# A change to a kernel

A Trainium2 kernel in Tile for eight cores. Each change is traced through the code before it is run; then its result is given, and at the end why.

## The inputs

From the reference program:

~~~python
kernel_name = 'mk_decoder_postln_d1_seqx_r4_ecc4c3'
~~~

The reference program's inputs, by name, type and shape, before any split over the cores:

~~~text
x: bfloat16 [32, 256, 256]
ctx_1024: bfloat16 [32, 120, 256]
fside_1xSxS2_0: bfloat16 [1, 256, 120]
L0_attn_Wq: bfloat16 [256, 256]
L0_attn_Wk: bfloat16 [16, 256]
L0_attn_Wv: bfloat16 [16, 256]
L0_xattn_W1: bfloat16 [256, 256]
L0_xattn_b1: bfloat16 [256]
L0_xattn_W2: bfloat16 [256, 256]
L0_xattn_b2: bfloat16 [256]
L0_ffn_Wg: bfloat16 [8, 256]
L0_ffn_W1: bfloat16 [8, 1024, 256]
L0_ffn_b1: bfloat16 [8, 1024]
L0_ffn_Wo: bfloat16 [256, 512]
L0_ffn_bo: bfloat16 [256]
~~~

## The kernel

This version passes the check below. Lines that stand in the diff are not repeated here, as marked.

~~~python
import concourse.bass as bass
import concourse.tile as tile
from concourse import mybir
BF = mybir.dt.bfloat16
F32 = mybir.dt.float32
ALU = mybir.AluOpType
# ... lines 7 to 15 stand in the diff
        "x": (MESH, None, None),
        "ctx_1024": (MESH, None, None),
        "L0_ffn_W1": (MESH, None, None),
        "L0_ffn_b1": (MESH, None),
    }
def kernel(tc, ins, outs):
    nc = tc.nc
    x, ctxd, fside = ins["x"], ins["ctx_1024"], ins["fside_1xSxS2_0"]
    out = outs[0]
    from contextlib import ExitStack
    with ExitStack() as es:
        cp = es.enter_context(tc.sbuf_pool(name="cp", bufs=1))
# ... lines 28 to 34 stand in the diff
            nc.sync.dma_start(out=x_n[b][:], in_=x[b].rearrange("(t p) d -> p t d", p=128))
        wq_n = cp.tile([128, 2, 256], BF, name="wq_n")
        nc.scalar.dma_start(out=wq_n[:], in_=ins["L0_attn_Wq"].rearrange("(t p) d -> p t d", p=128))
        wkv_n = cp.tile([32, 256], BF, name="wkv_n")
        nc.scalar.dma_start(out=wkv_n[0:16, :], in_=ins["L0_attn_Wk"][:, :])
        nc.scalar.dma_start(out=wkv_n[16:32, :], in_=ins["L0_attn_Wv"][:, :])
        w1x = cp.tile([128, 2, 256], BF, name="w1x")
        nc.sync.dma_start(out=w1x[:], in_=ins["L0_xattn_W1"].rearrange("(t p) d -> p t d", p=128))
        w2x = cp.tile([128, 2, 256], BF, name="w2x")
        nc.sync.dma_start(out=w2x[:], in_=ins["L0_xattn_W2"].rearrange("(t p) d -> p t d", p=128))
        ctx_n = cp.tile([120, 4, 256], BF, name="ctx_n")
        nc.sync.dma_start(out=ctx_n[:], in_=ctxd.rearrange("b j d -> j b d"))
        fs = cp.tile([128, 2, 120], BF, name="fs")
        nc.sync.dma_start(out=fs[:], in_=fside[0].rearrange("(t p) j -> p t j", p=128))
        w1f = cp.tile([128, 8, 256], BF, name="w1f")
        nc.sync.dma_start(out=w1f[:], in_=ins["L0_ffn_W1"][0].rearrange("(k p) d -> p k d", p=128))
        wo_n = cp.tile([128, 2, 512], BF, name="wo_n")
        nc.sync.dma_start(out=wo_n[:], in_=ins["L0_ffn_Wo"].rearrange("(t p) d -> p t d", p=128))
        wg_n = cp.tile([8, 256], BF, name="wg_n")
        nc.sync.dma_start(out=wg_n[:], in_=ins["L0_ffn_Wg"][:, :])
        b1x = cp.tile([128, 2], BF, name="b1x")
        b2x = cp.tile([128, 2], BF, name="b2x")
        with nc.allow_non_contiguous_dma(reason="bias columns"):
            nc.sync.dma_start(out=b1x[:], in_=ins["L0_xattn_b1"].rearrange("(t p) -> p t", p=128))
            nc.sync.dma_start(out=b2x[:], in_=ins["L0_xattn_b2"].rearrange("(t p) -> p t", p=128))
        bo_b = cp.tile([128, 256], BF, name="bo_b")
        nc.sync.dma_start(out=bo_b[:], in_=ins["L0_ffn_bo"][:].partition_broadcast(128))
        idf = cp.tile([128, 128], F32, name="idf")
        nc.gpsimd.memset(idf[:], 0.0)
        nc.gpsimd.affine_select(out=idf[:], in_=idf[:], pattern=[[-1, 128]], compare_op=ALU.not_equal,
                                fill=1.0, base=0, channel_multiplier=1)
        ident = cp.tile([128, 128], BF, name="ident")
        nc.vector.tensor_copy(ident[:], idf[:])
        negh = cp.tile([128, 8], F32, name="negh")
        nc.gpsimd.memset(negh[:], -0.5)
        upper = cp.tile([128, 128], BF, name="upper")
        nc.gpsimd.memset(upper[:], 1.0)
        nc.gpsimd.affine_select(out=upper[:], in_=upper[:], pattern=[[1, 128]], compare_op=ALU.is_gt,
                                fill=0.0, base=0, channel_multiplier=-1)
        ones = cp.tile([128, 128], BF, name="ones")
        nc.gpsimd.memset(ones[:], 1.0)
        one8 = cp.tile([128, 8], F32, name="one8")
        nc.gpsimd.memset(one8[:], 1.0)
# ... lines 78 to 92 stand in the diff
        p = pm.tile([128, 2, 256], BF, name="p_t", tag="m")
        for kt in range(2):
            for mt in range(2):
                T(p[:, kt, mt * 128:(mt + 1) * 128], wq_n[:, mt, kt * 128:(kt + 1) * 128])
        nc.scalar.copy(wqT[:], p[:])
        wvT = cp.tile([128, 2, 16], BF, name="wvT")
        wkz = cp.tile([128, 2, 2, 4, 32], BF, name="wkz")
        nc.vector.memset(wkz[:], 0.0)
        p = pm.tile([128, 2, 32], BF, name="p_t", tag="m")
        for kt in range(2):
            T(p[:, kt, :], wkv_n[:, kt * 128:(kt + 1) * 128])
        nc.vector.tensor_copy(wvT[:], p[:, :, 16:32])
        for e in range(2):
            for kt in range(2):
                nc.vector.tensor_copy(wkz[:, kt, e, :, 16 * e:16 * e + 16],
                                      p[:, kt, 0:16].unsqueeze(1).to_broadcast([128, 4, 16]))
        xT = [cp.tile([128, 2, 256], BF, name=f"xT{b}") for b in range(4)]
        qT = [cp.tile([128, 2, 256], BF, name=f"qT{b}") for b in range(4)]
        kT = [cp.tile([128, 2, 256], BF, name=f"kT{b}") for b in range(4)]
        va = [cp.tile([128, 2, 17], BF, name=f"va{b}") for b in range(4)]
        def qkv(b):
            p = pm.tile([128, 2, 256], BF, name="p_t", tag="m")
            for kt in range(2):
# ... lines 116 to 127 stand in the diff
                    nc.tensor.matmul(p[:, e, :], wkz[:, kt, e].rearrange("p a b -> p (a b)"), xT[b][:, kt, :],
# ... lines 129 to 156 stand in the diff
                for kt in range(2):
                    s = pbig.tile([128, 4, 256], F32, name="s", tag="big")
                    for e in range(2):
                        for gi in range(2):
                            r = 32 * (g0 + gi)
                            nc.tensor.matmul(s[:, 2 * gi + e, :],
                                             kT[b][r:r + 32, e, kt * 128:(kt + 1) * 128],
                                             qT[b][r:r + 32, mt, :], start=True, stop=True)
# ... lines 165 to 182 stand in the diff
        def xprep():
            w2T = cp.tile([128, 2, 256], BF, name="w2T")
            p = pm.tile([128, 2, 256], BF, name="p_t", tag="m")
            for kt in range(2):
# ... lines 187 to 192 stand in the diff
                for m in range(2):
# ... lines 194 to 199 stand in the diff
                for m in range(2):
# ... lines 201 to 206 stand in the diff
                for m in range(2):
                    nc.tensor.matmul(p[:, ot:ot + 1], w2T[:, m, ot * 128:(ot + 1) * 128], b1x[:, m:m + 1],
                                     start=m == 0, stop=m == 1)
# ... lines 210 to 221 stand in the diff
                for kt in range(2):
# ... lines 223 to 234 stand in the diff
                                 start=ot == 0, stop=ot == 1)
            for t in range(2):
                nc.vector.scalar_tensor_tensor(mb[:, :, t, :], p[:], 1.0 / 16,
                                               fs[:, t, :].unsqueeze(1).to_broadcast([128, 4, 120]),
                                               ALU.mult, ALU.add)
        wall = cp.tile([128, 8, 2048], BF, name="wall")
        wgT = cp.tile([128, 2, 8], BF, name="wgT")
# ... lines 242 to 268 stand in the diff
                    T(p[:, k, t * 128:(t + 1) * 128], wo_n[:, t, k * 128:(k + 1) * 128])
            nc.vector.tensor_copy(woT[:], p[:])
        def transpose_tokens(dst, src):
            p = pm.tile([128, 2, 256], BF, name="p_t", tag="m")
            for kt in range(2):
# ... lines 274 to 282 stand in the diff
            p = pm.tile([128, 2, 120], F32, name="p_t", tag="m")
            for t in range(2):
# ... lines 285 to 290 stand in the diff
            nc.vector.tensor_reduce(nm[:], s2[:], axis=AX.X, op=ALU.max, negate=True)
            P2 = wp.tile([128, 2, 120], BF, name="P2")
            sm = sp.tile([128, 2], F32, name="sm")
# ... lines 294 to 299 stand in the diff
            for t in range(2):
# ... lines 301 to 329 stand in the diff
            for t in range(2):
# ... lines 331 to 336 stand in the diff
            nc.vector.tensor_tensor(oh[:], iota8[:].unsqueeze(1).to_broadcast([128, 2 * TG, 8]),
                                    fi[:].rearrange("p k t -> p (k t)").unsqueeze(2).to_broadcast([128, 2 * TG, 8]),
                                    ALU.is_equal)
            ohs = wp.tile([128, TG, 8], BF, name="ohs")
            nc.vector.tensor_tensor(ohs[:], oh[:, 0:TG, :], oh[:, TG:2 * TG, :], ALU.add)
            p = pm.tile([128, TG + 1, 8], F32, name="p_t", tag="m")
            nc.tensor.matmul(p[:, 0:TG, :].rearrange("p a b -> p (a b)"), upper[:],
                             ohs[:].rearrange("p a b -> p (a b)"),
                             start=True, stop=False, skip_group_check=True)
            for t in range(TG):
# ... lines 347 to 355 stand in the diff
            nc.vector.tensor_tensor(base[:], inc[:], cnt[:], ALU.subtract)
            slot = sp.tile([128, TG, 8], F32, name="slot")
            nc.vector.tensor_tensor(slot[:], p[:, 0:TG, :], base[:].unsqueeze(1).to_broadcast([128, TG, 8]), ALU.add)
            pr = sp.tile([128, 2, TG, 8], F32, name="pr")
            nc.vector.tensor_tensor(pr[:], oh[:].rearrange("p (k t) e -> p k t e", k=2),
                                    slot[:].unsqueeze(1).to_broadcast([128, 2, TG, 8]), ALU.mult)
# ... lines 362 to 374 stand in the diff
            nc.scalar.activation(eg[:], d[:], ACTF.Exp)
            zs = sp.tile([128, TG], F32, name="zs")
            nc.vector.tensor_reduce(zs[:], eg[:], axis=AX.X, op=ALU.add)
            us = sp.tile([128, TG], F32, name="us")
            nc.vector.tensor_tensor(us[:], eg[:, :, 0], eg[:, :, 1], ALU.add)
            dn = sp.tile([128, TG], F32, name="dn")
            nc.vector.scalar_tensor_tensor(dn[:], zs[:], 1e-9, us[:], ALU.mult, ALU.add)
            rd = sp.tile([128, TG], F32, name="rd")
            nc.vector.reciprocal(rd[:], dn[:])
            nc.vector.scalar_tensor_tensor(wts[g][:], eg[:, :, 0:2], 0.5, rd[:].unsqueeze(2).to_broadcast([128, TG, 2]),
# ... lines 385 to 411 stand in the diff
                                      reason="all scatters land first")
        wflat = wall[:].rearrange("p e f -> p (e f)")
        def expert(g, v):
            p = pm.tile([128, 2, 128], BF, name="p_t", tag="m")
# ... lines 416 to 461 stand in the diff
                inc = cc.remote_dma_broadcast_einops(every[b][:], res[b][:].rearrange("p a b -> p (a b)"),
                                                     remote_sem=recv, repeat="R p f -> S p R f")
                cc.wait_inc(recv, inc, acquire=[every[b][:]])
            for t in range(2):
# ... lines 466 to 500 stand in the diff
~~~

## The check

Each version is built for the chip and then run in the instruction-level simulator with its race detector on. The run must end, and the outputs must be finite and agree with the reference within bounds. A version can fail by a data race, a semaphore race, a deadlock, NaN or inf, wrong values, a read of memory that it has not written, or a refusal by the build. The simulator fills memory that was never written with NaN and refuses most reads of bytes that still belong to an earlier tile. Tile gives a tile its slot at its first write; tiles of one tag take their slots in the order in which the code first writes them, while other ready work may be reordered; a deadlock over slots is found when the kernel is built.

## Change 1, to the kernel above

~~~diff
--- before.py
+++ after.py
@@ -7,9 +7,10 @@
 ACTF = mybir.ActivationFunctionType
 AX = mybir.AxisListType
 ALL = [list(range(8))]
-TG = 4
-NH = 4 * TG + 8
-NV = NH // 2
+GROUPS = [[0, 1], [2, 3]]
+TGS = [2 * len(bs) for bs in GROUPS]
+NVS = [2 * t + 7 for t in TGS]
+GOF = {b: (g, 2 * i) for g, bs in enumerate(GROUPS) for i, b in enumerate(bs)}
 MESH = ("core_a", "core_b", "hbm")
 def input_shard_spec():
     return {
@@ -28,7 +29,7 @@
         wp = es.enter_context(tc.sbuf_pool(name="wp", bufs=2))
         sp = es.enter_context(tc.sbuf_pool(name="sp", bufs=4))
         pbig = es.enter_context(tc.psum_pool(name="pbig", bufs=2))
-        po = es.enter_context(tc.psum_pool(name="po", bufs=2))
+        po = es.enter_context(tc.psum_pool(name="po", bufs=1))
         pm = es.enter_context(tc.psum_pool(name="pm", bufs=2))
         x_n = [cp.tile([128, 2, 256], BF, name=f"x_n{b}") for b in range(4)]
         for b in range(4):
@@ -78,15 +79,14 @@
         iota8 = cp.tile([128, 8], F32, name="iota8")
         nc.gpsimd.iota(iota8[:], pattern=[[1, 8]], base=0, channel_multiplier=0,
                        allow_small_or_imprecise_dtypes=True)
-        iota64 = cp.tile([1, NH], F32, name="iota64")
-        nc.gpsimd.iota(iota64[:], pattern=[[64, NH]], base=0, channel_multiplier=0,
+        iotat = cp.tile([1, max(NVS)], F32, name="iotat")
+        nc.gpsimd.iota(iotat[:], pattern=[[128, max(NVS)]], base=0, channel_multiplier=0,
                        allow_small_or_imprecise_dtypes=True)
-        xg = [cp.tile([128, NV, 256], BF, name=f"xg{g}") for g in range(2)]
+        xg = [cp.tile([128, NVS[g], 256], BF, name=f"xg{g}") for g in range(2)]
         nc.gpsimd.memset(xg[1][:], 0.0)
-        Xs = [nc.dram_tensor(f"Xs{g}", [NV * 128, 256], BF).ap() for g in range(2)]
-        Ys = [nc.dram_tensor(f"Ys{g}", [NV * 128, 256], BF).ap() for g in range(2)]
-        for g in range(2):
-            nc.sync.dma_start(out=Xs[g].rearrange("(p v) d -> p (v d)", p=128), in_=xg[1][:].rearrange("p v d -> p (v d)"))
+        Xs = [nc.dram_tensor(f"Xs{g}", [NVS[g] * 128, 256], BF).ap() for g in range(2)]
+        Ys = [nc.dram_tensor(f"Ys{g}", [NVS[g] * 128, 512], BF).ap() for g in range(2)]
+        xg = [cp.tile([128, NVS[g], 256], BF, name=f"xg{g}") for g in range(2)]
         def T(dst, src):
             nc.tensor.transpose(dst, src, ident[0:src.shape[0], 0:src.shape[0]])
         wqT = cp.tile([128, 2, 256], BF, name="wqT")
@@ -116,12 +116,14 @@
                 for t in range(2):
                     T(p[:, kt, t * 128:(t + 1) * 128], x_n[b][:, t, kt * 128:(kt + 1) * 128])
             nc.vector.tensor_copy(xT[b][:], p[:])
+            yield
             p = pm.tile([128, 2, 256], F32, name="p_t", tag="m")
             for mt in range(2):
                 for kt in range(2):
                     nc.tensor.matmul(p[:, mt, :], wqT[:, kt, mt * 128:(mt + 1) * 128], xT[b][:, kt, :],
                                      start=kt == 0, stop=kt == 1)
             nc.scalar.copy(qT[b][:], p[:])
+            yield
             p = pm.tile([128, 2, 256], F32, name="p_t", tag="m")
             for e in range(2):
                 for kt in range(2):
@@ -129,28 +131,41 @@
                                      start=kt == 0, stop=kt == 1)
             nc.vector.tensor_copy(kT[b][:], p[:])
             nc.vector.memset(va[b][:, :, 16:17], 1.0)
+            yield
             p = pm.tile([128, 2, 16], F32, name="p_t", tag="m")
             for t in range(2):
                 for kt in range(2):
                     nc.tensor.matmul(p[:, t, :], xT[b][:, kt, t * 128:(t + 1) * 128], wvT[:, kt, :],
                                      start=kt == 0, stop=kt == 1)
             nc.vector.tensor_copy(va[b][:, :, 0:16], p[:])
-        def ln(z, outp):
+        def ln(z, outp, last=None):
             st = sp.tile([128, 2, 6], F32, name="st")
             mv = sp.tile([128, 2, 2], F32, name="mv")
             for t in range(2):
                 nc.vector.bn_stats(st[:, t, :], z[:, t, :])
                 nc.vector.bn_aggr(mv[:, t, :], st[:, t, :])
+            rs = sp.tile([128, 2], F32, name="rs")
             ve = sp.tile([128, 2], F32, name="ve")
-            nc.gpsimd.tensor_scalar(ve[:], mv[:, :, 1], 1e-5, None, ALU.add)
-            rs = sp.tile([128, 2], F32, name="rs")
+            nc.vector.tensor_scalar(ve[:], mv[:, :, 1], 1e-5, None, ALU.add)
             nc.gpsimd.tensor_tensor(rs[:], ve[:], negh[:, 0:2], ALU.pow)
-            for t in range(2):
-                nc.vector.tensor_scalar(outp[:, t, :], z[:, t, :], mv[:, t, 0:1], rs[:, t:t + 1],
+            n = 256 if last is None else 255
+            for t in range(2):
+                nc.vector.tensor_scalar(outp[:, t, 0:n], z[:, t, 0:n], mv[:, t, 0:1], rs[:, t:t + 1],
                                         ALU.subtract, ALU.mult)
+            if last is not None:
+                for t in range(2):
+                    nc.gpsimd.tensor_scalar(last[:, t:t + 1], z[:, t, 255:256], mv[:, t, 0:1], rs[:, t:t + 1],
+                                            ALU.subtract, ALU.mult)
         x1 = [cp.tile([128, 2, 256], BF, name=f"x1_{b}") for b in range(4)]
         def attention(b):
-            o = [po.tile([128, 16, 17], F32, name="o", tag="o") for t in range(2)]
+            o = [po.tile([128, 16, 17], F32, name=f"o{t}", tag=f"o{t}") for t in range(2)]
+            def pv(hg, Ps):
+                for hh in range(4):
+                    for t in range(2):
+                        for kt in range(2):
+                            nc.tensor.matmul(o[t][:, hg * 4 + hh, :], Ps[kt][:, hh, t * 128:(t + 1) * 128],
+                                             va[b][:, kt, :], start=kt == 0, stop=kt == 1)
+            prev = None
             for hg in range(4):
                 mt, g0 = hg // 2, 2 * (hg % 2)
                 Ps = []
@@ -165,18 +180,21 @@
                     P = wp.tile([128, 4, 256], BF, name="P", bufs=4)
                     nc.scalar.activation(P[:], s[:], ACTF.Exp, scale=0.25)
                     Ps.append(P)
-                for hh in range(4):
-                    for t in range(2):
-                        for kt in range(2):
-                            nc.tensor.matmul(o[t][:, hg * 4 + hh, :], Ps[kt][:, hh, t * 128:(t + 1) * 128],
-                                             va[b][:, kt, :], start=kt == 0, stop=kt == 1)
+                    yield
+                if prev is not None:
+                    pv(hg - 1, prev)
+                prev = Ps
+            yield
+            pv(3, prev)
+            yield
             z = wp.tile([128, 2, 256], F32, name="z1")
             for t in range(2):
                 r = sp.tile([128, 16], F32, name="r16")
                 nc.vector.reciprocal(r[:], o[t][:, :, 16])
                 nc.vector.tensor_tensor(z[:, t, :].rearrange("p (h d) -> p h d", d=16), o[t][:, :, 0:16],
                                         r[:].unsqueeze(2).to_broadcast([128, 16, 16]), ALU.mult)
-            nc.gpsimd.tensor_tensor(z[:], z[:], x_n[b][:], ALU.add)
+                nc.gpsimd.tensor_tensor(z[:, t, :], z[:, t, :], x_n[b][:, t, :], ALU.add)
+            yield
             ln(z, x1[b])
         G = cp.tile([128, 2, 480], BF, name="G")
         mb = cp.tile([128, 4, 2, 120], F32, name="mb")
@@ -187,6 +205,7 @@
                 for mt in range(2):
                     T(p[:, kt, mt * 128:(mt + 1) * 128], w2x[:, mt, kt * 128:(kt + 1) * 128])
             nc.vector.tensor_copy(w2T[:], p[:])
+            yield
             wcT = cp.tile([128, 2, 256], BF, name="wcT")
             p = pm.tile([128, 2, 256], F32, name="p_t", tag="m")
             for it in range(2):
@@ -194,6 +213,7 @@
                     nc.tensor.matmul(p[:, it, :], w1x[:, m, it * 128:(it + 1) * 128], w2T[:, m, :],
                                      start=m == 0, stop=m == 1)
             nc.vector.tensor_copy(wcT[:], p[:])
+            yield
             wc = cp.tile([128, 2, 256], BF, name="wc")
             p = pm.tile([128, 2, 256], F32, name="p_t", tag="m")
             for ot in range(2):
@@ -201,6 +221,7 @@
                     nc.tensor.matmul(p[:, ot, :], w2T[:, m, ot * 128:(ot + 1) * 128], w1x[:, m, :],
                                      start=m == 0, stop=m == 1)
             nc.vector.tensor_copy(wc[:], p[:])
+            yield
             bc = cp.tile([128, 2], F32, name="bc")
             p = pm.tile([128, 2], F32, name="p_t", tag="m")
             for ot in range(2):
@@ -210,12 +231,14 @@
             nc.vector.tensor_tensor(bc[:], p[:], b2x[:], ALU.add)
             bcr = cp.tile([128, 2, 128], BF, name="bcr")
             nc.vector.tensor_copy(bcr[:], bc[:].unsqueeze(2).to_broadcast([128, 2, 128]))
+            yield
             ctxT = cp.tile([128, 2, 480], BF, name="ctxT")
             for kt in range(2):
                 p = pm.tile([128, 480], BF, name="p_t", tag="m")
                 for b in range(4):
                     T(p[:, b * 120:(b + 1) * 120], ctx_n[:, b, kt * 128:(kt + 1) * 128])
                 nc.vector.tensor_copy(ctxT[:, kt, :], p[:])
+            yield
             kpT = cp.tile([128, 2, 480], BF, name="kpT")
             for ot in range(2):
                 p = pm.tile([128, 480], F32, name="p_t", tag="m")
@@ -223,12 +246,14 @@
                     nc.tensor.matmul(p[:], wcT[:, kt, ot * 128:(ot + 1) * 128], ctxT[:, kt, :],
                                      start=kt == 0, stop=kt == 1)
                 nc.vector.tensor_scalar(kpT[:, ot, :], p[:], bc[:, ot:ot + 1], None, ALU.add)
+            yield
             for it in range(2):
                 p = pm.tile([128, 480], F32, name="p_t", tag="m")
                 for ot in range(2):
                     nc.tensor.matmul(p[:], wc[:, ot, it * 128:(it + 1) * 128], kpT[:, ot, :],
                                      start=ot == 0, stop=ot == 1)
                 nc.vector.tensor_scalar(G[:, it, :], p[:], 1.0 / 16, None, ALU.mult)
+            yield
             p = pm.tile([128, 4, 120], F32, name="p_t", tag="m")
             for ot in range(2):
                 nc.tensor.matmul(p[:].rearrange("p b j -> p (b j)"), bcr[:, ot, :], kpT[:, ot, :],
@@ -242,27 +267,28 @@
         woT = cp.tile([128, 4, 256], BF, name="woT")
         def fprep():
             w1c = cp.tile([128, 8, 256], BF, name="w1c")
-            for k in range(8):
-                nc.vector.tensor_tensor(w1c[:, k, :], w1f[:, k, :], w1f[:, k, 255:256].to_broadcast([128, 256]),
-                                        ALU.subtract)
+            nc.gpsimd.tensor_tensor(w1c[:], w1f[:], w1f[:, :, 255:256].to_broadcast([128, 8, 256]), ALU.subtract)
             mine = cp.tile([128, 2, 1024], BF, name="mine")
             for kt in range(2):
                 p = pm.tile([128, 8, 128], BF, name="p_t", tag="m")
                 for k in range(8):
                     T(p[:, k, :], w1c[:, k, kt * 128:(kt + 1) * 128])
                 nc.vector.tensor_copy(mine[:, kt, :], p[:].rearrange("p a b -> p (a b)"))
+                yield
             nc.sync.dma_start(out=mine[127:128, 1, :], in_=ins["L0_ffn_b1"][:, :])
             with tc.collective(replica_groups=ALL, shared_outs=[wall[:]], sems=1) as cc:
                 (recv,) = cc.sems
                 inc = cc.remote_dma_broadcast_einops(wall[:], mine[:].rearrange("p a b -> p (a b)"),
                                                      remote_sem=recv, repeat="R p f -> S p R f")
                 cc.wait_inc(recv, inc, acquire=[wall[:]])
+            yield
             wgc = cp.tile([8, 256], BF, name="wgc")
             nc.vector.tensor_tensor(wgc[:], wg_n[:], wg_n[:, 255:256].to_broadcast([8, 256]), ALU.subtract)
             p = pm.tile([128, 2, 8], BF, name="p_t", tag="m")
             for kt in range(2):
                 T(p[:, kt, :], wgc[:, kt * 128:(kt + 1) * 128])
             nc.vector.tensor_copy(wgT[:], p[:])
+            yield
             p = pm.tile([128, 4, 256], BF, name="p_t", tag="m")
             for k in range(4):
                 for t in range(2):
@@ -274,9 +300,10 @@
                 for t in range(2):
                     T(p[:, kt, t * 128:(t + 1) * 128], src[:, t, kt * 128:(kt + 1) * 128])
             nc.vector.tensor_copy(dst[:], p[:])
-        x2 = [cp.tile([128, 2, 256], BF, name=f"x2_{b}") for b in range(4)]
-        xs = [cp.tile([128, 2, 256], BF, name=f"xs_{b}") for b in range(4)]
-        xsT = [cp.tile([128, 2, 256], BF, name=f"xsT_{b}") for b in range(4)]
+        xs = [cp.tile([128, 2, 256], BF, name=f"xs{b}") for b in range(4)]
+        l255 = [cp.tile([128, 2], F32, name=f"l255_{b}") for b in range(4)]
+        for b in range(4):
+            nc.gpsimd.memset(xs[b][:, :, 255:256], 1.0)
         def xattn(b):
             x1T = wp.tile([128, 2, 256], BF, name="x1T")
             transpose_tokens(x1T, x1[b])
@@ -285,6 +312,7 @@
                 for kt in range(2):
                     nc.tensor.matmul(p[:, t, :], x1T[:, kt, t * 128:(t + 1) * 128],
                                      G[:, kt, b * 120:(b + 1) * 120], start=kt == 0, stop=kt == 1)
+            yield
             s2 = wp.tile([128, 2, 120], F32, name="s2")
             nc.vector.tensor_tensor(s2[:], p[:], mb[:, b], ALU.add)
             nm = sp.tile([128, 2], F32, name="nm")
@@ -294,6 +322,7 @@
             for t in range(2):
                 nc.scalar.activation(P2[:, t, :], s2[:, t, :], ACTF.Exp, bias=nm[:, t:t + 1],
                                      accum_out=sm[:, t:t + 1])
+            yield
             rm = sp.tile([128, 2], F32, name="rm")
             nc.vector.reciprocal(rm[:], sm[:])
             pt = pm.tile([120, 2, 128], BF, name="p_t", tag="m")
@@ -301,29 +330,33 @@
                 T(pt[:, t, :], P2[:, t, :])
             P2T = wp.tile([120, 2, 128], BF, name="P2T")
             nc.vector.tensor_copy(P2T[:], pt[:])
+            yield
             p = pm.tile([128, 2, 256], F32, name="p_t", tag="m")
             for t in range(2):
                 nc.tensor.matmul(p[:, t, :], P2T[:, t, :], ctx_n[:, b, :], start=True, stop=True)
+            yield
             z = wp.tile([128, 2, 256], F32, name="z2")
             for t in range(2):
                 nc.vector.scalar_tensor_tensor(z[:, t, :], p[:, t, :], rm[:, t:t + 1], x1[b][:, t, :],
                                                ALU.mult, ALU.add)
-            ln(z, x2[b])
-            nc.gpsimd.tensor_copy(xs[b][:, :, 0:255], x2[b][:, :, 0:255])
-            nc.gpsimd.memset(xs[b][:, :, 255:256], 1.0)
-            transpose_tokens(xsT[b], xs[b])
+            xsT = wp.tile([128, 2, 256], BF, name="xsT")
+            ln(z, xs[b], last=l255[b])
+            yield
+            transpose_tokens(xsT, xs[b])
+            yield
+            gate(b, xsT)
         x2b = [cp.tile([128, 2, 256], F32, name=f"x2b{b}") for b in range(4)]
-        m8 = [cp.tile([128, TG, 8], F32, name=f"m8_{g}") for g in range(2)]
-        mi = [cp.tile([128, TG, 8], mybir.dt.uint32, name=f"mi{g}") for g in range(2)]
-        wts = [cp.tile([128, TG, 2], F32, name=f"wts{g}") for g in range(2)]
-        posi = [cp.tile([128, 2, TG], mybir.dt.uint32, name=f"posi{g}") for g in range(2)]
-        emap = [cp.tile([1, NH], mybir.dt.int32, name=f"emap{g}") for g in range(2)]
-        def gate(b):
-            g, t0 = b // 2, 2 * (b % 2)
+        m8 = [cp.tile([128, TGS[g], 8], F32, name=f"m8_{g}") for g in range(2)]
+        mi = [cp.tile([128, TGS[g], 8], mybir.dt.uint32, name=f"mi{g}") for g in range(2)]
+        wts = [cp.tile([128, TGS[g], 2], F32, name=f"wts{g}") for g in range(2)]
+        posi = [cp.tile([128, 2, TGS[g]], mybir.dt.uint32, name=f"posi{g}") for g in range(2)]
+        emap = [cp.tile([1, NVS[g]], mybir.dt.int32, name=f"emap{g}") for g in range(2)]
+        def gate(b, xsT):
+            g, t0 = GOF[b]
             p = pm.tile([128, 2, 8], F32, name="p_t", tag="m")
             for t in range(2):
                 for kt in range(2):
-                    nc.tensor.matmul(p[:, t, :], xsT[b][:, kt, t * 128:(t + 1) * 128], wgT[:, kt, :],
+                    nc.tensor.matmul(p[:, t, :], xsT[:, kt, t * 128:(t + 1) * 128], wgT[:, kt, :],
                                      start=kt == 0, stop=kt == 1)
             lg = sp.tile([128, 2, 8], F32, name="lg")
             nc.vector.tensor_copy(lg[:], p[:])
@@ -331,6 +364,7 @@
                 nc.vector.max(m8[g][:, t0 + t, :], lg[:, t, :])
                 nc.vector.max_index(mi[g][:, t0 + t, :], m8[g][:, t0 + t, :], lg[:, t, :])
         def route(g):
+            TG, NV = TGS[g], NVS[g]
             fi = sp.tile([128, 2, TG], F32, name="fi")
             nc.vector.tensor_copy(fi[:], mi[g][:, :, 0:2].rearrange("p t k -> p k t"))
             oh = wp.tile([128, 2 * TG, 8], BF, name="oh")
@@ -347,9 +381,9 @@
                 nc.tensor.matmul(p[:, t + 1:, :], ones[:], ohs[:, t:t + 1, :].to_broadcast([128, TG - t, 8]),
                                  start=False, stop=t == TG - 1, skip_group_check=True)
             c0 = sp.tile([128, 8], F32, name="c0")
-            nc.vector.tensor_scalar(c0[:], p[:, TG, :], 31.5, 536870912.0, ALU.add, ALU.add)
+            nc.vector.tensor_scalar(c0[:], p[:, TG, :], 63.5, 1073741824.0, ALU.add, ALU.add)
             cnt = sp.tile([128, 8], F32, name="cnt")
-            nc.vector.tensor_scalar(cnt[:], c0[:], -536870912.0, None, ALU.add)
+            nc.vector.tensor_scalar(cnt[:], c0[:], -1073741824.0, None, ALU.add)
             inc = sp.tile([128, 8], F32, name="inc")
             nc.vector.tensor_tensor_scan(inc[:], one8[:], cnt[:], 0.0, ALU.mult, ALU.add)
             base = sp.tile([128, 8], F32, name="base")
@@ -362,13 +396,14 @@
             pf = sp.tile([128, 2, TG], F32, name="pf")
             nc.vector.tensor_reduce(pf[:], pr[:], axis=AX.X, op=ALU.add)
             nc.vector.tensor_copy(posi[g][:], pf[:])
-            ge = sp.tile([1, NH, 8], F32, name="ge")
-            nc.vector.tensor_tensor(ge[:], iota64[:].unsqueeze(2).to_broadcast([1, NH, 8]),
-                                    inc[0:1, :].unsqueeze(1).to_broadcast([1, NH, 8]), ALU.is_ge)
-            ef = sp.tile([1, NH], F32, name="ef")
+            ge = sp.tile([1, NV, 8], F32, name="ge", bufs=2)
+            nc.vector.tensor_tensor(ge[:], iotat[:, 0:NV].unsqueeze(2).to_broadcast([1, NV, 8]),
+                                    inc[0:1, :].unsqueeze(1).to_broadcast([1, NV, 8]), ALU.is_ge)
+            ef = sp.tile([1, NV], F32, name="ef")
             nc.vector.tensor_reduce(ef[:], ge[:], axis=AX.X, op=ALU.add)
             nc.vector.tensor_scalar(emap[g][:], ef[:], 7.0, 2048.0, ALU.min, ALU.mult)
         def weights(g):
+            TG = TGS[g]
             d = sp.tile([128, TG, 8], F32, name="d8")
             nc.vector.tensor_tensor(d[:], m8[g][:], m8[g][:, :, 0:1].to_broadcast([128, TG, 8]), ALU.subtract)
             eg = sp.tile([128, TG, 8], F32, name="eg")
@@ -385,27 +420,30 @@
                                            ALU.mult, ALU.mult)
             sc = sp.tile([128, TG], F32, name="sc")
             nc.vector.tensor_tensor(sc[:], us[:], rd[:], ALU.mult)
-            for bb in range(2):
+            for bb, b in enumerate(GROUPS[g]):
                 for t in range(2):
-                    b = 2 * g + bb
-                    nc.vector.scalar_tensor_tensor(x2b[b][:, t, :], bo_b[:], sc[:, 2 * bb + t:2 * bb + t + 1],
-                                                   x2[b][:, t, :], ALU.mult, ALU.add)
+                    q = sc[:, 2 * bb + t:2 * bb + t + 1]
+                    nc.vector.scalar_tensor_tensor(x2b[b][:, t, 0:255], bo_b[:, 0:255], q, xs[b][:, t, 0:255],
+                                                   ALU.mult, ALU.add)
+                    nc.vector.scalar_tensor_tensor(x2b[b][:, t, 255:256], bo_b[:, 255:256], q, l255[b][:, t:t + 1],
+                                                   ALU.mult, ALU.add)
         def dispatch(g):
+            TG, NV = TGS[g], NVS[g]
             scat = []
             for tt in range(TG):
                 for k in range(2):
                     d = nc.gpsimd.indirect_dma_start(
                         out=Xs[g][:, :],
                         out_offset=bass.IndirectOffsetOnAxis(ap=posi[g][:, k, tt:tt + 1], axis=0),
-                        in_=xs[2 * g + tt // 2][:, tt % 2, :], in_offset=None,
+                        in_=xs[GROUPS[g][tt // 2]][:, tt % 2, :], in_offset=None,
                         bounds_check=NV * 128 - 1, oob_is_err=False)
                     for o in scat:
                         tc.declare_no_dep(d.ins, o, reason="slots of two pairs differ")
                     scat.append(d.ins)
-            n = NV // 3
-            for c in range(3):
-                ld = nc.sync.dma_start(out=xg[g][:, c * n:(c + 1) * n, :],
-                                       in_=Xs[g].rearrange("(v p) d -> p v d", p=128)[:, c * n:(c + 1) * n, :])
+            cuts = [0, NV // 4, NV // 2, NV]
+            for c0, c1 in zip(cuts, cuts[1:]):
+                ld = nc.sync.dma_start(out=xg[g][:, c0:c1, :],
+                                       in_=Xs[g].rearrange("(v p) d -> p v d", p=128)[:, c0:c1, :])
                 for o in scat:
                     tc.add_manual_dep(ld.ins, o.name,
                                       mybir.DependencyInfo(mybir.DependencyClass.Sync, mybir.DependencyReason.DATA),
@@ -416,46 +454,47 @@
             for kt in range(2):
                 T(p[:, kt, :], xg[g][:, v, kt * 128:(kt + 1) * 128])
             xgT = wp.tile([128, 2, 128], BF, name="xgT")
-            nc.vector.tensor_copy(xgT[:], p[:])
-            h = pbig.tile([128, 2, 4, 128], F32, name="h", tag="big")
-            for s in range(2):
-                off = nc.values_load(emap[g][0:1, 2 * v + s:2 * v + s + 1], engines=[mybir.EngineType.PE],
-                                     min_val=0, max_val=7 * 2048,
-                                     skip_runtime_bounds_check_because="the map is clamped to the last expert")
-                for c in (4, 5, 6, 7, 0, 1, 2, 3):
-                    for kt in range(2):
-                        nc.tensor.matmul(h[:, c // 4, c % 4, s * 64:(s + 1) * 64],
-                                         wflat[:, kt * 1024 + c * 128:kt * 1024 + c * 128 + 7 * 2048 + 128][:, bass.ds(off, 128)],
-                                         xgT[:, kt, s * 64:(s + 1) * 64], start=kt == 0, stop=kt == 1)
-            th = wp.tile([128, 4, 128], BF, name="th")
-            nc.scalar.activation(th[:], h[:, 1], ACTF.Tanh, scale=0.5)
-            u = wp.tile([128, 4, 128], BF, name="u")
-            nc.vector.scalar_tensor_tensor(u[:], th[:], 1.0, h[:, 0], ALU.add, ALU.mult)
-            eo = po.tile([128, 256], F32, name="eo", tag="o")
-            for k in range(4):
-                nc.tensor.matmul(eo[:], u[:, k, :], woT[:, k, :], start=k == 0, stop=k == 3)
-            y = wp.tile([128, 256], BF, name="y", bufs=4)
-            nc.scalar.copy(y[:], eo[:])
-            nc.sync.dma_start(out=Ys[g][v * 128:(v + 1) * 128, :], in_=y[:])
+            nc.scalar.copy(xgT[:], p[:])
+            h = pbig.tile([128, 2, 512], F32, name="h", tag="big")
+            off = nc.values_load(emap[g][0:1, v:v + 1], engines=[mybir.EngineType.PE],
+                                 min_val=0, max_val=7 * 2048,
+                                 skip_runtime_bounds_check_because="the map is clamped to the last expert")
+            for c in (1, 0):
+                for kt in range(2):
+                    w0 = kt * 1024 + c * 512
+                    nc.tensor.matmul(h[:, c, :], xgT[:, kt, :],
+                                     wflat[:, w0:w0 + 7 * 2048 + 512][:, bass.ds(off, 512)],
+                                     start=kt == 0, stop=kt == 1)
+            th = wp.tile([128, 512], BF, name="th")
+            nc.scalar.activation(th[:], h[:, 1, :], ACTF.Tanh, scale=0.5)
+            u = wp.tile([128, 512], BF, name="u", bufs=4)
+            nc.vector.scalar_tensor_tensor(u[:], th[:], 1.0, h[:, 0, :], ALU.add, ALU.mult)
+            nc.sync.dma_start(out=Ys[g][v * 128:(v + 1) * 128, :], in_=u[:])
         res = [cp.tile([128, 2, 256], BF, name=f"res{b}") for b in range(4)]
         every = [cp.tile([128, 8, 512], BF, name=f"every{b}") for b in range(4)]
         def combine(b):
-            g = b // 2
+            g, t0 = GOF[b]
             z = wp.tile([128, 2, 256], F32, name="z3")
             for t in range(2):
-                tt = 2 * (b % 2) + t
-                cs = []
+                tt = t0 + t
+                gt = pbig.tile([128, 4, 128], F32, name="gt", tag="big")
                 for k in range(2):
-                    c = wp.tile([128, 256], BF, name="cg", bufs=8)
+                    c = wp.tile([128, 512], BF, name="cg", bufs=4)
                     nc.gpsimd.indirect_dma_start(
                         out=c[:], out_offset=None, in_=Ys[g][:, :],
                         in_offset=bass.IndirectOffsetOnAxis(ap=posi[g][:, k, tt:tt + 1], axis=0),
-                        bounds_check=NV * 128 - 1, oob_is_err=False)
-                    cs.append(c)
-                nc.vector.scalar_tensor_tensor(z[:, t, :], cs[0][:], wts[g][:, tt, 0:1], x2b[b][:, t, :],
-                                               ALU.mult, ALU.add)
-                nc.vector.scalar_tensor_tensor(z[:, t, :], cs[1][:], wts[g][:, tt, 1:2], z[:, t, :],
-                                               ALU.mult, ALU.add)
+                        bounds_check=NVS[g] * 128 - 1, oob_is_err=False)
+                    dg = wp.tile([128, 128], BF, name="dg")
+                    nc.vector.tensor_scalar(dg[:], ident[:], wts[g][:, tt, k:k + 1], None, ALU.mult)
+                    for m in range(4):
+                        nc.tensor.matmul(gt[:, m, :], c[:, m * 128:(m + 1) * 128], dg[:],
+                                         start=(k == 0 and m == 0), stop=k == 1, skip_group_check=True)
+                gts = wp.tile([128, 4, 128], BF, name="gts")
+                nc.scalar.copy(gts[:], gt[:])
+                p = pm.tile([128, 256], F32, name="p_t", tag="m")
+                for k in range(4):
+                    nc.tensor.matmul(p[:], gts[:, k, :], woT[:, k, :], start=k == 0, stop=k == 3)
+                nc.vector.tensor_tensor(z[:, t, :], p[:], x2b[b][:, t, :], ALU.add)
             ln(z, res[b])
             with tc.collective(replica_groups=ALL, shared_outs=[every[b][:]], sems=1) as cc:
                 (recv,) = cc.sems
@@ -466,35 +505,46 @@
                 nc.sync.dma_start(
                     out=out.rearrange("(r b) (t p) d -> b t p r d", b=4, p=128)[b, t],
                     in_=every[b][:, :, t * 256:(t + 1) * 256])
-        qkv(0)
-        fprep()
-        qkv(1)
-        attention(0)
-        xprep()
-        xattn(0)
-        gate(0)
-        qkv(2)
-        attention(1)
-        xattn(1)
-        gate(1)
-        route(0)
-        dispatch(0)
-        qkv(3)
-        attention(2)
-        xattn(2)
-        gate(2)
+        def steps(gen):
+            for _ in gen:
+                yield
+        def run(gen):
+            for _ in gen:
+                pass
+        def chain(*gens):
+            for gen in gens:
+                yield from gen
+        def each(fn, *args):
+            for a in args:
+                fn(*a)
+                yield
+        def weave(main, side, ratio):
+            acc = 0.0
+            for _ in main:
+                acc += ratio
+                while acc >= 1:
+                    acc -= 1
+                    next(side, None)
+            run(side)
+        run(qkv(0))
+        for g in range(2):
+            nc.vector.memset(xg[g][:], 0.0)
+            nc.sync.dma_start(out=Xs[g].rearrange("(p v) d -> p (v d)", p=128),
+                              in_=xg[g][:].rearrange("p v d -> p (v d)"))
+        weave(attention(0), chain(fprep(), qkv(1), xprep()), 1.5)
+        weave(attention(1), chain(xattn(0), qkv(2)), 1)
+        weave(attention(2), chain(xattn(1), each(route, (0,)), each(dispatch, (0,)), qkv(3)), 1)
         weights(0)
-        attention(3)
-        xattn(3)
-        gate(3)
+        weave(attention(3), chain(xattn(2), each(expert, *[(0, v) for v in range(4)])), 1)
+        weave(xattn(3), each(expert, *[(0, v) for v in range(4, 8)]), 0.7)
         route(1)
         dispatch(1)
-        for v in range(NV):
+        for v in range(8, NVS[0]):
             expert(0, v)
         weights(1)
         for b in range(2):
             combine(b)
-        for v in range(NV):
+        for v in range(NVS[1]):
             expert(1, v)
         for b in range(2, 4):
             combine(b)
~~~

### Trace

1. Hunks in order.
   - Constants: TGS=[4,4], NVS=[15,15], GOF.
   - `po` has bufs=1.
   - `iotat` has step 128; `xg` is allocated twice; Xs/Ys are resized.
   - qkv, attention, xprep, fprep and xattn become generators. `o` gets tags o0/o1, and pv lags one head group.
   - `ln` gains `last`; xs and l255 replace x2; xsT moves to `wp`.
   - Routing rounds to 128. dispatch gets new cuts. expert has 512-wide matmuls and stores u. combine weights through `dg` and applies woT.
   - The driver uses `weave`.

2. PSUM. `big` holds at most [128,2,512] F32 = 4 KiB = 2 banks, x2 = 4. o0 and o1 take 16*17*4 = 1088 B, one bank each at bufs=1 = 2. `m` takes one bank, x2 = 2. The total is 8, exactly the PSUM page's bank count.

3. SBUF change per partition.
   - `cp`: xg +3072 if the two lists share tags, x2 -4096, xsT -4096, small tiles about +30.
   - `wp`: xsT +2048, u +2048, y -2048, cg 8*512 to 4*1024 = 0, dg +512, gts +2048.
   - `sp`: ge goes from 4*768 to 2*480, -2112.
   - The net is about -2.5 KiB, so the passing footprint is not exceeded.

4. Does the double `xg` break a slot? Both lists use names xg0/xg1 in a bufs=1 pool, so each name shares one slot. The old xg1 has one accessor, the gpsimd memset. The old xg0 is never written, so it never takes a slot. The new tiles are first written by `nc.vector.memset(xg[g][:], 0.0)`; for xg1 that follows the release of the old tile, which only the old memset holds up. No later instruction names the old tile, so no cycle forms. Odd code, but the bytes read later come from the new tiles.

5. Rounding: count + 63.5 + 2^30, where fp32 spacing is 128. Count 0: 63.5 goes to 0. Count 1: 64.5 goes to 128. Count 128: 191.5 goes to 128. Count 129: 192.5 goes to 256. The capacity question is 1024 pairs over 8 experts: sum ceil(c/128) <= (1024+8*127)/128 = 15.9, so at most 15 = NVS. Posi stays below 1920. Block v compares 128v with inc, and unused trailing blocks clamp to 7. The map is right.

6. Xs is zeroed by `"(p v) d -> p (v d)"`, 128*15 rows, traced before dispatch. Scatters overwrite the used rows. The cuts are 0, 3, 7, 15 and cover every block, with manual dependencies on the scatters. Padding rows are zero, hence h=0 and u=0, with no NaN.

7. Expert. `xgT[:, kt, :]` has K=128 and M=128; the rhs is 512 wide. w0 is 0, 512, 1024 or 1536. The last slice ends at 1536+14336+512 = 16384 = 8*2048, in bounds. `h[:, c, :]` fills exactly one bank, and start/stop over kt encloses one group. c=1 is the old chunks 4..7, the tanh half. `u` takes one PSUM input and one SBUF input, legal on VectorE. All 15 Ys blocks are stored: 0..3, 4..7 and 8..14 for group 0, 0..14 for group 1.

8. Does the single start in combine corrupt `gt`? It is [128,4,128] F32 = 2048 B, one bank. At k=0, m=0 start clears the bank's bits. By the PSUM page of the Trainium skill, a later write without the flag overwrites where bits are clear and adds where they are set. m=1,2,3 at k=0 therefore overwrite; k=1 m=0..3 add. Under Tile, two TensorE instructions in one bank keep queue order, and the same page says PSUM writes land in issue order. The result is sum over k of c_k^T diag(w_k), laid out [hidden, token]. `gts[:, k, :]` as lhsT against `woT[:, k, :]` gives [token,256]. The 0.5 remains in wts. Correct algebra; rounding the weights to bf16 is small.

9. Attention lag. At hg=1, P slots hold two of hg=0 and two of hg=1 = 4 = bufs, then pv(0) frees two. At hg=2 the new pair takes those; pv(1) follows. At hg=3 pv(2), then pv(3). Each kt pair in `o[t]` is consecutive within its bank, so a later start clears bits only of finished groups. `o` is read before the next attention writes it. Score matmuls with gi=0 and gi=1 land in separate banks, so the row-tile collision warning does not apply between those two.

10. Can yields deadlock `m`? xattn holds one `p` across a yield at two places. While it is side work, attention uses only `big` and `o`. With xattn(3) as main, an expert takes the second `m` slot and frees it through `nc.scalar.copy(xgT[:], p[:])` in the same call. Ratio 0.7 gives at most one expert per main step. One slot is always recyclable. qkv, fprep and xprep yield after evacuating.

11. Program order of producers. qkv(1) and xprep are exhausted within the first `weave`, before attention(1) and xattn(0); fprep writes wgT before the first gate. qkv(2) precedes attention(2). Gates 0 and 1 precede route(0), then dispatch(0), then qkv(3), all before attention(3). xattn(2) and xattn(3) precede route(1). `gate` is resolved at call time after its definition. TG and NV are local in route and dispatch, TG also in weights.

12. Column 255: xs[..255] is 1.0 from the gpsimd memset, and ln writes only 0:255. The true value goes to l255 by a gpsimd tensor_scalar on SBUF operands, read by `weights`. For x1 and res, n=256, so every byte is written. The broadcast subtract in fprep is [128,8,1] to [128,8,256] in SBUF, legal for GpSimd. b1 still overwrites mine[127,1,:] after both copies.

13. Weighing: no step found a fault. The riskiest new access is the four-region accumulation in `gt`, closed by `start=(k == 0 and m == 0)` with the whole tile in one bank. The residual doubt is the builder's treatment of the unwritten first xg0. The forecast is a pass.

Verdict before the run: it passes the check (chance of passing: 80 in 100).

### Result

The version passed the check.

## Why change 1 passed

A near version produced NaN or inf:

~~~text
concourse.bass_interp.WorkerFailure: Worker process crashed during simulation: 1 (exit code 1), 2 (exit code 1), 3 (exit code 1), 4 (exit code 1), 5 (exit code 1), 6 (exit code 1), 7 (exit code 1), 8 (exit code 1)
Worker 1 raised bass_rust.NonfiniteError: Xs0 has 30976 nan elements, 31.510416666666668%
(The other workers' errors are in this exception's `raised`, and on stderr.)
~~~

From that version to this one:

~~~diff
--- before.py
+++ after.py
@@ -528,4 +528,8 @@
             run(side)
         run(qkv(0))
+        for g in range(2):
+            nc.vector.memset(xg[g][:], 0.0)
+            nc.sync.dma_start(out=Xs[g].rearrange("(p v) d -> p (v d)", p=128),
+                              in_=xg[g][:].rearrange("p v d -> p (v d)"))
         weave(attention(0), chain(fprep(), qkv(1), xprep()), 1.5)
         weave(attention(1), chain(xattn(0), qkv(2)), 1)
~~~

The place that could most easily break is the padding in `Xs`. `route` rounds each expert's count up to 128 rows, so scatters in `dispatch` fill only the used rows, yet the loads `xg[g][:, c0:c1, :]` read all `NV * 128` = 1920 rows. Hunk 3 removes the old zeroing of `Xs` from `xg[1]`, which had protected the padding in the passing kernel. Hunk 22 puts back `nc.vector.memset(xg[g][:], 0.0)` and the `nc.sync.dma_start(out=Xs[g]...)` before the first dispatch; Tile orders the later scatters and loads after that store.

The near version differs only by those four added lines, and its run stops with `Xs0 has 30976 nan elements, 31.510416666666668%`. That is 121 rows of 256 out of 98304 elements, or 384 rows: likely the first load of `cuts`, blocks 0 to 2. The scatters had written the other 263 rows.

The rule is that never-written memory is NaN in the simulator and a load may not meet it; it comes from the stated check and the message. What the unwritten rows would hold on a chip is not shown here. Each row's hidden values depend on its own input, but `combine` gathers only used rows; harm there is not run.

The trace in hindsight. Step 6 decided it: the `Xs` zeroing precedes dispatch, the cuts 0, 3, 7, 15 cover every block, and padding rows are zero. The pass settles step 4's question about the twice-made `xg` and step 13's about its unwritten first copy. Step 13 names `gt` as riskiest, while the near version shows the padding rows were the more exposed place. No step rested on left-out lines.

To carry over. When a change resizes a scattered DRAM buffer or moves its zero fill, check that every row a later full load reads, padding included, is written before that load.
